# A change to a kernel

A Trainium2 kernel in Tile. Each change is traced through the code before it is run; then its result is given, and at the end why.

## The inputs

From the reference program:

~~~python
kernel_name = 'mk_gnn_preln_d4_gnn_r16_1c521f'
~~~

The reference program's inputs, by name, type and shape:

~~~text
x: float32 [3125, 256]
src: int32 [103125]
dst: int32 [103125]
edge_attr_18: float32 [103125, 18]
edge_attr_64: float32 [103125, 64]
edge_type_8: int32 [103125]
edge_weight: float32 [103125]
L0_gnn_Wqkv: float32 [256, 512]
L0_gnn_bqkv: float32 [512]
L0_gnn_Wk_rpe: float32 [18, 128]
L0_gnn_bk_rpe: float32 [128]
L0_gnn_Wq_rpe: float32 [18, 128]
L0_gnn_bq_rpe: float32 [128]
L1_gnn_Wq: float32 [256, 256]
L1_gnn_bq: float32 [256]
L1_gnn_Wk: float32 [256, 256]
L1_gnn_bk: float32 [256]
L1_gnn_Wv: float32 [256, 256]
L1_gnn_bv: float32 [256]
L1_gnn_We: float32 [64, 32]
L1_gnn_be: float32 [32]
L1_gnn_Wo: float32 [256, 256]
L1_gnn_bo: float32 [256]
L1_gnn_ln1_g: float32 [256]
L1_gnn_ln1_b: float32 [256]
L1_gnn_ln2_g: float32 [256]
L1_gnn_ln2_b: float32 [256]
L1_gnn_W1: float32 [256, 1024]
L1_gnn_b1: float32 [1024]
L1_gnn_W2: float32 [1024, 256]
L1_gnn_b2: float32 [256]
L1_gnn_alpha: float32 [1]
L1_gnn_beta: float32 [1]
L2_gnn_weight: float32 [8, 256, 256]
L2_gnn_gamma: float32 [256]
L2_gnn_beta: float32 [256]
L3_gnn_W: float32 [256, 256]
L3_gnn_attn_l: float32 [4, 64]
L3_gnn_attn_r: float32 [4, 64]
L3_gnn_bias: float32 [256]
~~~

## The kernel

This version passes the check below. Parts that the changes do not touch are left out, as marked.

~~~python
import numpy as np
import concourse.bacc as bacc
import concourse.bass as bass
import concourse.tile as tile
from concourse import mybir
from concourse.bass_utils import run_bass_kernel_spmd
F32 = mybir.dt.float32
F32R = mybir.dt.float32r
BF16 = mybir.dt.bfloat16
I32 = mybir.dt.int32
I16 = mybir.dt.int16
AF = mybir.ActivationFunctionType
OP = mybir.AluOpType
AX = mybir.AxisListType
PSUM = bass.MemoryType.PSUM
DRAM = bass.MemoryType.DRAM
N, E, D = 3125, 103125, 256
NB, B = 125, 25
CT = 34
CAP = 128 * CT
EP = E + CAP
HT = 806
BIG = 1.0e30
RW = 400
def run(steps):
    while True:
        try:
# ... lines 28 to 33 stand in the diff
        self.behind = []
# ... lines 35 to 80 stand in the diff
        else:
            for k in range(2):
                nc.scalar.activation(t[:, k], p[:, k], AF.Identity, scale=gb[:, 0, k:k + 1], bias=gb[:, 1, k:k + 1])
        return t
    def project(self, out, xT, w, c0, c1):
        nc = self.nc
        for k in range(2):
            nc.tensor.matmul(out, lhsT=xT[:, k], rhs=w[:, k, c0:c1], start=k == 0, stop=k == 1)
    def split(self, hilo, x):
        nc = self.nc
        nc.scalar.copy(hilo[:, 0], x)
        nc.vector.tensor_sub(hilo[:, 1], x, hilo[:, 0].bitcast(F32))
    def split3(self, pool, parts, x, scale=1.0):
        nc = self.nc
        r = pool.tile(list(x.shape), F32, name="s3")
        nc.scalar.activation(parts[:, 0], x, AF.Copy, scale=scale)
        nc.vector.scalar_tensor_tensor(r, x, scale, parts[:, 0], op0=OP.mult, op1=OP.subtract)
        nc.scalar.copy(parts[:, 1], r)
        nc.vector.tensor_sub(parts[:, 2], r, parts[:, 1])
    def bcast_row(self, t, src):
        P, n = t.shape
        self.nc.sync.dma_start(t, bass.AP(tensor=src.tensor, offset=src.offset, ap=[[0, P], [1, n]]))
# ... lines 103 to 109 left out
    def run(self, upto=4):
        tc, nc = self.tc, self.nc
        with self.pool("const", 1) as self.c, self.pool("dram", 1, DRAM) as self.d:
# ... lines 113 to 121 left out
            with cmp.Else():
# ... lines 123 to 130 left out
                else:
                    self.nc.sync.dma_start(self.O["out"], (self.X1, self.X2, self.X3)[upto - 1])
    def constants(self):
# ... lines 134 to 136 left out
                       allow_small_or_imprecise_dtypes=True)
        self.iota_p = c.tile([128, 1], F32, name="iota_p")
        nc.gpsimd.iota(self.iota_p, pattern=[[0, 1]], base=0, channel_multiplier=1,
                       allow_small_or_imprecise_dtypes=True)
        self.iota_n = c.tile([128, B + 1], F32, name="iota_n")
        nc.gpsimd.iota(self.iota_n, pattern=[[NB, B + 1]], base=0, channel_multiplier=0,
                       allow_small_or_imprecise_dtypes=True)
        self.ident = c.tile([128, 128], F32, name="ident")
        nc.vector.tensor_scalar(self.ident, self.iota_f, self.iota_p, None, op0=OP.is_equal)
        self.identb = c.tile([128, 128], BF16, name="identb")
        nc.vector.tensor_copy(self.identb, self.ident)
        self.ones = c.tile([128, 128], F32, name="ones")
# ... lines 149 to 154 stand in the diff
        self.S0 = c.tile([NB, B], F32, name="S0")
        self.mid = c.tile([NB, B], F32, name="mid")
        self.half = c.tile([NB, B], F32, name="half")
    def memory(self):
        d = self.d
        self.T0kv = d.tile([N, 2, 384], F32, name="T0kv")
        self.T0q = d.tile([N, 3, 128], BF16, name="T0q")
        self.R = d.tile([EP, RW], F32, name="R")
        self.EPD = d.tile([B, 128, CT, 32], F32, name="EPD")
        self.X1 = d.tile([N, D], F32, name="X1")
        self.H1 = d.tile([N, D], F32, name="H1")
        self.T1q = d.tile([N, 2, D], F32, name="T1q")
# ... lines 167 to 176 left out
        self.srcD = d.tile(sh, I32, name="srcD")
        self.ixD = d.tile(sh, I32, name="ixD")
# ... lines 179 to 183 left out
        self.BD = d.tile([B, 2], I32, name="BD")
        self.BS = d.tile([B, 2], I32, name="BS")
# ... lines 186 to 188 left out
    def offset(self, row, b, eng=None):
        eng = eng or self.nc.sync
        if len(self.behind) > 1 and eng is self.nc.sync:
# ... lines 192 to 198 left out
    def prologue(self, a, w, ps):
        tc, nc, I = self.tc, self.nc, self.I
        dg = a.tile([128, HT], I32, name="dg")
        nc.sync.dma_start(dg, I["dst"][:128 * HT].rearrange("(p t) -> p t", p=128))
        sg = a.tile([128, HT], I32, name="sg")
        nc.scalar.dma_start(sg, I["src"][:128 * HT].rearrange("(p t) -> p t", p=128))
        dn = a.tile([128, HT], I32, name="dn")
# ... lines 206 to 210 left out
        for b in range(1, B + 1):
            if b % 2:
                j = w.tile([128, HT], F32, name="j")
                nc.vector.tensor_scalar(j, dg, float(NB * b), 0.0, op0=OP.is_lt, op1=OP.add,
# ... lines 215 to 220 left out
        nc.vector.tensor_scalar(ev[:, 0], ev[:, 1], 0.5, HT / 2.0, op0=OP.mult, op1=OP.add)
# ... lines 222 to 225 left out
        meta = a.tile([128, B, CT, 3], I32, name="meta")
# ... lines 227 to 232 left out
        G = 31
        ni = a.tile([128, NB, G], BF16, name="ni")
        nc.gpsimd.iota(ni, pattern=[[1, NB], [0, G]], base=0, channel_multiplier=0,
                       allow_small_or_imprecise_dtypes=True)
        hi = a.tile([128, HT], I32, name="hi")
        nc.vector.tensor_scalar(hi, sg, -62.0, 1.0 / NB, op0=OP.add, op1=OP.mult)
        lo = a.tile([128, HT], BF16, name="lo")
        nc.vector.scalar_tensor_tensor(lo, hi, -float(NB), sg, op0=OP.mult, op1=OP.add)
# ... lines 241 to 243 left out
        for g in range(HT // G):
            gs = slice(g * G, (g + 1) * G)
            oh = w.tile([128, B, G], BF16, name="oh")
            nc.vector.tensor_tensor(oh, hf[:, None, gs].to_broadcast([128, B, G]), ni[:, :B], op=OP.is_equal)
            ol = w.tile([128, NB, G], BF16, name="ol")
            nc.vector.tensor_tensor(ol, lo[:, None, gs].to_broadcast([128, NB, G]), ni, op=OP.is_equal)
            for u in range(G):
                t = g * G + u
                nc.tensor.matmul(ph, lhsT=ol[:, :, u], rhs=oh[:, :, u], start=t == 0, stop=t == HT - 1)
        H = a.tile([NB, B], F32, name="H")
        nc.vector.tensor_copy(H, ph)
        above = a.tile([128, 128], F32, name="above")
        nc.vector.tensor_scalar(above, self.iota_f, self.iota_p, None, op0=OP.is_gt)
# ... lines 257 to 261 left out
        nc.vector.tensor_tensor_scan(inc[:, 1:], self.ones[:NB, :B], pt[:, 1], 0.0,
                                     op0=OP.mult, op1=OP.add)
        nc.vector.tensor_add(self.S0, inc[:, :B], pt[:, 0])
        nc.vector.tensor_copy(self.rp_src, inc[0:1])
        nc.vector.tensor_scalar(self.half, H, 0.5, -0.5, op0=OP.mult, op1=OP.add)
# ... lines 267 to 269 left out
        nc.vector.scalar_tensor_tensor(j, dn, 0.0, dg, op0=OP.add, op1=OP.is_lt, accum_out=un)
# ... lines 271 to 274 left out
        nc.vector.tensor_scalar(u[:, 3:4], u[:, 0:1], -1.0, 1.0, op0=OP.mult, op1=OP.add)
        for k, rp, bd in ((1, self.rp_dst, self.BD), (2, self.rp_src, self.BS)):
            cn = a.tile([1, B], F32, name="cn%d" % k)
            nc.vector.tensor_sub(cn, rp[:, 1:], rp[:, :B])
            nc.vector.tensor_scalar(cn, cn, CAP + 0.5, 0.0, op0=OP.is_gt, op1=OP.add,
                                    accum_out=u[:, k:k + 1])
            bi = a.tile([1, B, 2], I32, name="bi%d" % k)
            nc.vector.tensor_scalar(bi[:, :, 0], rp[:, :B], -63.5, 1.0 / 128, op0=OP.add, op1=OP.mult)
            nc.vector.tensor_scalar(bi[:, :, 1], rp[:, 1:], 63.5, 1.0 / 128, op0=OP.add, op1=OP.mult)
            if k == 1:
                nc.vector.tensor_scalar_mul(bi, bi, u[:, 3:4])
                uh = a.tile([1, 1], F32, name="uh")
                nc.vector.tensor_scalar_mul(uh, u[:, 0:1], float(HT))
# ... lines 288 to 313 left out
        nc.vector.scalar_tensor_tensor(bad, dl, NB - 0.5, b2, op0=OP.is_gt, op1=OP.add)
        chi = a.tile(sh, I32, name="chi")
        nc.vector.tensor_scalar(chi, src, -62.0, 1.0 / NB, op0=OP.add, op1=OP.mult)
# ... lines 317 to 319 left out
        nc.vector.scalar_tensor_tensor(clo, chi, -float(NB), src, op0=OP.mult, op1=OP.add)
        nc.vector.scalar_tensor_tensor(clo, bad, 1000.0, clo, op0=OP.mult, op1=OP.add)
        clb = a.tile(sh, BF16, name="clb")
        nc.vector.tensor_copy(clb, clo)
        nc.vector.tensor_scalar_mul(bad, bad, float(1 << 20))
        si = a.tile(sh, I32, name="si")
        nc.vector.tensor_copy(si, src)
        ix = a.tile(sh, I32, name="ix")
        nc.vector.scalar_tensor_tensor(ix, src, 8.0, rel, op0=OP.mult, op1=OP.add)
# ... lines 329 to 331 left out
        for nm, t, r in (("r0", dl, self.DLR), ("r1", clo, self.LOR)):
            q = a.tile([CT, B, 128], BF16, name=nm)
# ... lines 334 to 340 left out
    def l0_tables(self, a, l, pp):
        nc, I = self.nc, self.I
# ... lines 343 to 346 left out
        for b in range(B):
            sl = slice(b * NB, (b + 1) * NB)
            x = l.tile([NB, D], F32, name="x")
            nc.sync.dma_start(x, I["x"][sl])
            h = l.tile([NB, D], F32, name="h")
            run(self.norm(l, x, h, AF.Relu))
# ... lines 353 to 361 left out
            nc.sync.dma_start(self.T0kv[sl], kv2.bitcast(F32))
            nc.scalar.dma_start(self.T0q[sl], q3)
# ... lines 364 to 368 left out
    def onehot_edges(self, pool, ids, t0, t1, name):
        n = t1 - t0
        o = pool.tile([128, n, NB], F32, name=name)
        self.nc.vector.tensor_tensor(
            o, ids[:, t0:t1, None].to_broadcast([128, n, NB]),
            self.iota_f[:, None, :NB].to_broadcast([128, n, NB]), op=OP.is_equal)
        return o
    def onehot_act(self, pool, neg, t0, t1, name):
        nc = self.nc
        o = pool.tile([128, t1 - t0, NB], F32, name=name)
        for t in range(t0, t1):
            nc.scalar.activation(o[:, t - t0], self.iota_f[:, :NB], AF.Abs, bias=neg[:, t:t + 1])
        nc.scalar.activation(o, o, AF.Relu, bias=self.ones[:, 0:1], scale=-1.0)
        return o
    def l0_edges(self):
        tc, nc, I = self.tc, self.nc, self.I
        with (self.pool("e0", 1) as c, self.pool("ew", 2) as w, self.pool("er", 3) as w3,
# ... lines 386 to 411 left out
            nc.vector.tensor_scalar(mask, self.iota_f, self.iota_p, -2.0, op0=OP.is_le, op1=OP.mult)
# ... lines 413 to 419 left out
            for b in range(B):
                sl = slice(b * NB, (b + 1) * NB)
                v = self.offset(self.rp_dst, b)
                ea = c.tile([19, CAP], F32, name="ea")
                self.behind.append(nc.sync.dma_start(ea, I["ea18"][:, bass.ds(v, CAP)]))
                nc.sync.dma_start(e64[0:65], I["ea64"][:, bass.ds(v, CAP)])
                kv = w.tile([NB, 2, 384], F32R, name="kv")
                nc.sync.dma_start(kv.bitcast(F32), self.T0kv[sl])
# ... lines 428 to 434 left out
                oh = w.tile([128, B, CT], BF16, name="oh")
                nc.vector.tensor_tensor(oh, hi[:, b, None].to_broadcast([128, B, CT]), nit[:, :B], op=OP.is_equal)
                Xn = c.tile([NB, B, CT + 1], F32, name="Xn")
                for g in range(2):
                    p = ps1.tile([128, 17, B], F32, name="sm", bufs=2)
                    for u in range(17):
                        t = g * 17 + u
                        nc.tensor.matmul(p[:NB, u], lhsT=ol[:, :, t], rhs=oh[:, :, t], start=True, stop=True)
                    nc.scalar.copy(Xn[:, :, 1 + g * 17:18 + g * 17].rearrange("p h t -> p t h"), p[:NB])
                nc.vector.tensor_copy(Xn[:, :, 0], self.S0 if X is None else X[:, :, CT])
                X = w.tile([NB, B, CT + 1], F32, name="X")
                f = "p h t -> p (h t)"
                nc.vector.tensor_tensor_scan(X.rearrange(f), keep[:NB].rearrange(f), Xn.rearrange(f), 0.0,
                                             op0=OP.mult, op1=OP.add)
# ... lines 449 to 452 left out
                for t0 in range(0, CT, 4):
# ... lines 454 to 460 left out
                    nc.scalar.activation(m[:, :n], p[:, :n], AF.Relu)
                    q = ps1.tile([128, 17, B], F32, name="sm", bufs=2)
                    for i in range(n):
                        nc.tensor.matmul(q[:, i], lhsT=m[:, i], rhs=oh[:, :, t0 + i], start=True, stop=True)
                    nc.vector.tensor_mul(m2[:, 0, t0:t0 + n], q[:, :n],
                                         oh[:, :, t0:t0 + n].rearrange("p h t -> p t h"))
                for g in range(2):
                    p = ps1.tile([128, 17, B], F32, name="sm", bufs=2)
# ... lines 469 to 473 left out
                    nc.vector.tensor_mul(m2[:, 1, g * 17:(g + 1) * 17], p,
                                         oh[:, :, g * 17:(g + 1) * 17].rearrange("p h t -> p t h"))
# ... lines 476 to 478 left out
                pos = w.tile([128, CT], I32, name="pos")
# ... lines 480 to 518 left out
    def pipeline(self, first, second, between=None):
        last = None
        for b in range(B):
            state = first(b)
            if last is None:
# ... lines 524 to 528 left out
    def seg_masks(self, w, ps, ids, H):
        nc = self.nc
        d = w.tile([128, CT + 1], F32, name="d")
        nc.vector.memset(d[:, 0:CT + 1:CT], -BIG)
        dt = w.tile([128, CT - 1], F32, name="dt")
        nc.vector.tensor_tensor(dt, ids[:, 1:], ids[:, :-1], op=OP.not_equal)
        yield
        nc.vector.tensor_scalar_mul(d[:, 1:CT], dt, -BIG)
        yield
        nf = w.tile([128, H, CT], F32, name="nf")
        nc.scalar.copy(nf, d[:, None, 0:CT].to_broadcast([128, H, CT]))
        nb = w.tile([128, H, CT], F32, name="nb")
        nc.scalar.copy(nb, d[:, None, 1:CT + 1].to_broadcast([128, H, CT]))
# ... lines 542 to 552 stand in the diff
        nc.vector.tensor_tensor(et, si[:, 1:], si[:, :-1], op=OP.not_equal)
        yield
        nc.vector.tensor_scalar_mul(e[:, 1:256], et, -BIG)
        return nf, nb, e
    def seg_shift(self, w, ps, sc, masks, H):
        nc = self.nc
        nf, nb, e = masks
        def scan(name, neg, x, back, shape):
            o = w.tile(shape, F32, name=name)
            f = "p a b -> p (a b)"
            of, nf_, xf = ((t.rearrange(f) if len(t.shape) == 3 else t) for t in (o, neg, x))
            if back:
                of, nf_, xf = of[:, ::-1], nf_[:, ::-1], xf[:, ::-1]
            nc.vector.tensor_tensor_scan(of, nf_, xf, -BIG, op0=OP.add, op1=OP.max)
            return o
        s3 = [128, H, CT]
        F = scan("F", nf, sc, False, s3)
        yield
        G = scan("G", nb, F, True, s3)
        yield
# ... lines 573 to 582 stand in the diff
        yield
        g2 = G2.rearrange("h (p k) -> h k p", k=2)
# ... lines 585 to 591 stand in the diff
        yield
        G = scan("G", nb, F, True, s3)
        yield
        nc.vector.tensor_sub(sc, sc, G)
    def l0_attend(self):
        tc, nc, I = self.tc, self.nc, self.I
        GS = [(t, min(t + 4, CT)) for t in range(0, CT, 4)]
        with (self.pool("a1", 1) as a1, self.pool("aw", 2) as w, self.pool("ao", 3) as ohp,
              self.pool("arow", 12) as rw, self.pool("af", 1) as f,
              self.pool("aq", 2, PSUM) as pq, self.pool("ap", 1, PSUM) as ps):
            self.l1_weights(a1)
            ic = a1.tile([NB, CT, 128], F32, name="ic")
# ... lines 604 to 607 left out
            for b in range(B):
                sl = slice(b * NB, (b + 1) * NB)
# ... lines 610 to 612 left out
                self.behind.append(nc.sync.dma_start(q, self.T0q[sl]))
                rows, ohs = [], []
                sc = w.tile([128, 16, CT], F32, name="sc")
                pi = ps.tile([128, CT], F32, name="pi")
                for t0, t1 in GS:
# ... lines 618 to 620 left out
                    rows.append(r)
                    far = ohp.tile([NB, n, 128], F32, name="far")
                    nc.scalar.activation(far, ic[:, t0:t1], AF.Abs, bias=nmid[:, b:b + 1])
                    oht = ohp.tile([NB, n, 128], BF16, name="oht")
                    nc.vector.tensor_scalar(oht, far, self.half[:, b:b + 1], None, op0=OP.is_le)
                    p = pq.tile([128, n, 128], F32, name="p")
                    for u in range(n):
                        nc.tensor.matmul(pi[:, t0 + u:t0 + u + 1], lhsT=oht[:, u], rhs=self.next[:NB],
# ... lines 629 to 636 left out
                ids = w.tile([128, CT], F32, name="ids")
                nc.vector.tensor_scalar_add(ids, pi, -1.0)
                run(self.seg_shift(w, ps, sc, run(self.seg_masks(w, ps, ids, 16)), 16))
                agg = ps.tile([NB, 272], F32, name="agg")
                for g, ((t0, t1), r) in enumerate(zip(GS, rows)):
                    n = t1 - t0
                    nc.scalar.activation(r[:, :, 384:400], sc[:, :, t0:t1].rearrange("p h t -> p t h"), AF.Exp)
                    oh = self.onehot_edges(ohp, ids, t0, t1, "oh")
                    vv = r[:, :, 128:384].rearrange("p t (h d) -> p t h d", h=16)
                    eng = nc.gpsimd if g % 5 in (1, 3) else nc.vector
                    eng.tensor_tensor(vv, vv, r[:, :, 384:400, None].to_broadcast([128, n, 16, 16]), op=OP.mult)
                    for u in range(n):
                        t = t0 + u
                        nc.tensor.matmul(agg, lhsT=oh[:, u], rhs=r[:, u, 128:400], start=t == 0, stop=t == CT - 1)
                run(self.l0_finish(f, ps, agg, sl))
    def l1_weights(self, pool):
        nc, I = self.nc, self.I
# ... lines 654 to 659 left out
    def l0_finish(self, w, ps, agg, sl):
        nc, I = self.nc, self.I
        den = w.tile([NB, 16], F32, name="den")
        nc.vector.tensor_scalar_add(den, agg[:, 256:272], 1e-16)
# ... lines 664 to 667 left out
        nc.sync.dma_start(x, I["x"][sl])
        o = w.tile([NB, D], F32, name="o")
        nc.vector.tensor_mul(o.rearrange("p (h d) -> p h d", h=16),
                             agg[:, 0:256].rearrange("p (h d) -> p h d", h=16),
# ... lines 672 to 674 left out
        nc.sync.dma_start(self.X1[sl], x)
        yield
        h = w.tile([NB, D], F32, name="h")
        yield from self.norm(w, x, h, AF.Relu)
        yield
        nc.sync.dma_start(self.H1[sl], h)
        g = w.tile([NB, D], F32, name="g")
        yield from self.norm(w, h, g, AF.Identity)
        yield
        gT = yield from self.transpose(w, ps, g, "gT", self.ln1)
        yield
        p = ps.tile([NB, 512], F32, name="fp")
        self.project(p, gT, self.w1, 256, 768)
# ... lines 688 to 694 left out
        nc.sync.dma_start(self.T1kv[sl], kv.rearrange("p k n -> p (k n)")[:, 0:520])
        p = ps.tile([NB, 512], F32, name="fp")
        self.project(p[:, :256], gT, self.w1, 0, 256)
        yield
        yield
        y = w.tile([NB, 256], F32, name="y")
        nc.vector.tensor_add(y, p[:, :256], self.b1[:, :256])
        yield
        nc.scalar.mul(y, y, 32.0 ** -0.5)
        yield
        q2 = w.tile([NB, 2, 256], F32R, name="q2_")
        self.split(q2, y)
# ... lines 707 to 712 stand in the diff
              self.pool("bf", 1) as f, self.pool("bs", 1) as sg,
              self.pool("bq", 3, PSUM) as pq, self.pool("bp", 1, PSUM) as ps, tc.manual_schedule()):
            src = self.keep(a1, self.srcD, I32, "src")
            ring = a1.tile([128, M, L, 264], F32, name="ring")
            flat = ring.rearrange("p m l c -> p m (l c)")
            blocks, hot, qs = {}, {}, {}
            def slot(k):
                return 2 * k % M, L - 2 - 2 * k // M % (L - 1)
            def load(b):
                ew = w.tile([128, CT], F32, name="ew", bufs=3)
                nc.sync.dma_start(ew, self.ewD[:, b])
                ids = w.tile([128, CT], F32, name="ids", bufs=3)
                nc.sync.dma_start(ids, self.dlD[:, b])
                q = w.tile([NB, 2, D], F32R, name="q")
                nc.sync.dma_start(q.bitcast(F32), self.T1q[b * NB:(b + 1) * NB])
                ep = w.tile([128, CT, 32], F32, name="ep")
                nc.sync.dma_start(ep, self.EPD[b])
# ... lines 730 to 739 stand in the diff
                nc.gpsimd.indirect_dma_start(
                    out=flat[:, m0 + u, l0 * 264:l0 * 264 + 520], out_offset=None, in_=self.T1kv,
                    in_offset=bass.IndirectOffsetOnAxis(ap=src[:, b, 2 * g + u:2 * g + u + 1], axis=0))
            def onehot(k):
                hot[k // 2] = self.rows_of(w, self.DLR, 0, 2 * k, min(2 * k + 4, B * CT), "ohr")
            def expand(k):
                b, g = divmod(k, G)
                if k % 2 == 0:
                    r = hot.pop(k // 2)
                    oht = w.tile(list(r.shape), F32R, name="oht")
                    nc.vector.tensor_scalar(oht, r, self.iota_p[:NB], None, op0=OP.is_equal)
                    hot["now"] = oht
# ... lines 752 to 758 left out
            def score(k, part):
                b, g = divmod(k, G)
# ... lines 761 to 767 left out
                elif part == 1:
# ... lines 769 to 771 left out
            def before(b):
                ids, neg = blocks[b][1], blocks[b][4]
                nc.vector.tensor_scalar_mul(neg, ids, -1.0)
                masks[b] = yield from self.seg_masks(sg, ps, ids, 8)
            def rest(b):
                ew, ids, _, _, neg, sc = blocks.pop(b)
                nc.vector.tensor_mul(sc, sc, ew[:, None].to_broadcast([128, 8, CT]))
                yield
                yield from self.seg_shift(sg, ps, sc, masks.pop(b), 8)
                agg = ps.tile([NB, 264], F32, name="agg")
                vs, ohs = {}, {}
                def early(g):
# ... lines 784 to 790 stand in the diff
                    vv = v[:, :, 0:D].rearrange("p t (h d) -> p t h d", h=8)
                    eng = nc.gpsimd if g % 2 else nc.vector
                    eng.tensor_tensor(vv, vv, v[:, :, D:264, None].to_broadcast([128, 2, 8, 32]), op=OP.mult)
                def add(g):
# ... lines 795 to 814 stand in the diff
                    load(0)
                elif (k + 10) % G == 0 and 0 < (k + 10) // G < B:
                    load((k + 10) // G)
                if 0 <= k + 6 < K and k % 2 == 0:
                    onehot(k + 6)
                for u in range(2):
                    if 0 <= k + 4 < K:
                        gather(k + 4, u)
                    if u == 0 and 0 <= k + 3 < K:
# ... lines 824 to 837 stand in the diff
        self.wo = pool.tile([128, 2, D], F32, name="wo")
        self.load_w(self.wo, I["L1_gnn_Wo"])
        self.wa = pool.tile([128, 2, 1024], F32, name="wa")
        self.load_w(self.wa, I["L1_gnn_W1"])
        self.wb = pool.tile([128, 8, D], F32, name="wb")
        self.load_w(self.wb, I["L1_gnn_W2"])
        self.wr = pool.tile([128, 2, 8, D], F32, name="wr")
        for k in range(2):
            nc.scalar.dma_start(self.wr[:, k], I["L2_gnn_weight"][:, k * 128:(k + 1) * 128].rearrange("r p n -> p r n"))
        self.ba = pool.tile([128, 8], F32, name="ba")
        nc.sync.dma_start(self.ba, I["L1_gnn_b1"].rearrange("(k p) -> p k", p=128))
        self.bo = pool.tile([NB, D], F32, name="bo")
        self.bcast_row(self.bo, I["L1_gnn_bo"])
        self.bb = pool.tile([NB, D], F32, name="bb")
        self.bcast_row(self.bb, I["L1_gnn_b2"])
        self.ln2 = self.columns(pool, "ln2", I["L1_gnn_ln2_g"], I["L1_gnn_ln2_b"])
# ... lines 854 to 865 stand in the diff
        nc.vector.reciprocal(den, den)
        yield
        o = w.tile([NB, D], F32, name="o")
# ... lines 869 to 881 stand in the diff
        nc.vector.scalar_tensor_tensor(h, t, self.ab[:, 0:1], h, op0=OP.mult, op1=OP.add)
        yield
        g = w.tile([NB, D], F32, name="g")
        yield from self.norm(w, h, g, AF.Identity)
        yield
        gT = yield from self.transpose(w, ps, g, "gT", self.ln2)
        yield
        a = w.tile([128, 8, NB], F32, name="a")
        for j in range(2):
            p = ps.tile([128, 4, 128], F32, name="fp")
            for i in range(4):
                m = j * 4 + i
                for k in range(2):
                    nc.tensor.matmul(p[:, i, :NB], lhsT=self.wa[:, k, m * 128:(m + 1) * 128], rhs=gT[:, k],
                                     start=k == 0, stop=k == 1)
                if i == 1:
                    yield
            yield
            yield
            for i in range(4):
                m = j * 4 + i
                nc.scalar.activation(a[:, m], p[:, i, :NB], AF.Gelu, bias=self.ba[:, m:m + 1])
        yield
        p = ps.tile([NB, 512], F32, name="fp")
        for m in range(8):
# ... lines 907 to 913 stand in the diff
        nc.vector.scalar_tensor_tensor(h, t, self.ab[:, 1:2], h, op0=OP.mult, op1=OP.add)
# ... lines 915 to 933 stand in the diff
    def l2(self):
        tc, nc, I = self.tc, self.nc, self.I
        with (self.pool("c1", 1) as a1, self.pool("cg", 24) as gp, self.pool("coh", 3) as ohp,
              self.pool("cw", 3) as w, self.pool("cp", 2, PSUM) as ps, self.pool("cq", 1, PSUM) as pq):
            ix = self.keep(a1, self.ixD, I32, "ix")
            dl = self.keep(a1, self.dlD, F32, "dl")
            for b in range(B):
                sl = slice(b * NB, (b + 1) * NB)
                agg = ps.tile([NB, D], F32, name="agg")
                for t in range(CT):
                    if t % 17 == 0:
                        oh = self.onehot_edges(ohp, dl[:, b], t, t + 17, "oh")
# ... lines 946 to 949 left out
                    nc.tensor.matmul(agg, lhsT=oh[:, t % 17], rhs=r, start=t == 0, stop=t == CT - 1)
                s = w.tile([NB, D], F32, name="s")
                nc.scalar.copy(s, agg)
                nc.sync.dma_start(self.AGG[sl], s)
            self.l2_finish(a1, w, ps, pq)
    def l2_finish(self, a1, w, ps, pq):
        nc, I = self.nc, self.I
# ... lines 957 to 961 left out
        gb = self.columns(a1, "gb", I["L2_gnn_gamma"], I["L2_gnn_beta"])
        aggs = a1.tile([NB, B, D], F32, name="aggs")
        nc.sync.dma_start(aggs, self.AGG.rearrange("(b p) n -> p b n", p=NB))
        st = a1.tile([128, 2, B, 6], F32, name="st")
        for b in range(B):
            p = ps.tile([128, 2, NB], F32, name="tp")
            for k in range(2):
                nc.tensor.transpose(p[:, k], aggs[:, b, k * 128:(k + 1) * 128], self.ident[:NB, :NB])
                nc.vector.bn_stats(st[:, k, b], p[:, k])
        ss = a1.tile([128, 2, 2], F32, name="ss")
        for k in range(2):
            mv = w.tile([128, 2], F32, name="mv2")
            nc.vector.bn_aggr(mv, st[:, k].rearrange("p b s -> p (b s)"))
            rs, nm = run(self.rstd(w, mv, 128))
            nc.vector.tensor_mul(ss[:, 0, k:k + 1], rs, gb[:, 0, k:k + 1])
            nc.vector.scalar_tensor_tensor(ss[:, 1, k:k + 1], mv[:, 0:1], -1.0, ss[:, 0, k:k + 1],
                                           op0=OP.mult, op1=OP.mult)
            nc.vector.tensor_add(ss[:, 1, k:k + 1], ss[:, 1, k:k + 1], gb[:, 1, k:k + 1])
# ... lines 980 to 986 left out
        for b in range(B):
            sl = slice(b * NB, (b + 1) * NB)
            x = w.tile([NB, D], F32, name="x")
            nc.sync.dma_start(x, self.X2[sl])
# ... lines 991 to 994 left out
            nc.sync.dma_start(self.X3[sl], x)
            h = w.tile([NB, D], F32, name="h")
            run(self.norm(w, x, h, AF.Relu))
            hT = run(self.transpose(w, ps, h, "hT"))
            p = ps.tile([NB, D], F32, name="agg")
# ... lines 1000 to 1009 left out
            nc.sync.dma_start(self.T3[sl], f)
            nc.scalar.dma_start(self.T3r[sl], e3)
# ... lines 1012 to 1014 left out
    def l3(self):
        tc, nc, I = self.tc, self.nc, self.I
        with (self.pool("d1", 1) as a1, self.pool("dg", 3) as gp, self.pool("do", 4) as ohp,
              self.pool("dw", 2) as w, self.pool("dp", 2, PSUM) as ps):
            self.l3_weights(a1)
            src = self.keep(a1, self.srcD, I32, "src")
            dl = self.keep(a1, self.dlD, F32, "dl")
            for b in range(B):
                sl = slice(b * NB, (b + 1) * NB)
# ... lines 1024 to 1026 left out
                nc.sync.dma_start(er, self.T3r[sl])
                ids = dl[:, b]
# ... lines 1029 to 1040 left out
                nc.vector.scalar_tensor_tensor(sc.rearrange("p h t -> p t h"), z, 0.2, z, op0=OP.mult, op1=OP.max)
                run(self.seg_shift(w, ps, sc, run(self.seg_masks(w, ps, ids, 4)), 4))
                nc.scalar.activation(f[:, :, D:260], sc.rearrange("p h t -> p t h"), AF.Exp)
                agg = ps.tile([NB, 260], F32, name="agg")
                for t0 in range(0, CT, 2):
                    oh = self.onehot_edges(ohp, ids, t0, t0 + 2, "oh")
                    vv = f[:, t0:t0 + 2, 0:D].rearrange("p t (h d) -> p t h d", h=4)
                    nc.vector.tensor_mul(vv, vv, f[:, t0:t0 + 2, D:260, None].to_broadcast([128, 2, 4, 64]))
                    for u in range(2):
                        t = t0 + u
                        nc.tensor.matmul(agg, lhsT=oh[:, u], rhs=f[:, t], start=t == 0, stop=t == CT - 1)
                run(self.l3_finish(w, ps, agg, sl))
    def l3_finish(self, w, ps, agg, sl):
        nc = self.nc
        den = w.tile([NB, 4], F32, name="den")
        nc.vector.tensor_scalar_max(den, agg[:, D:260], 1e-30)
        nc.vector.reciprocal(den, den)
        x = w.tile([NB, D], F32, name="x")
        nc.sync.dma_start(x, self.X3[sl])
        o = w.tile([NB, D], F32, name="o")
        nc.vector.tensor_mul(o.rearrange("p (h d) -> p h d", h=4),
                             agg[:, 0:D].rearrange("p (h d) -> p h d", h=4),
# ... lines 1063 to 1065 left out
        nc.vector.tensor_add(x, x, o)
        nc.sync.dma_start(self.O["out"][sl], x)
    def general(self):
        tc, nc, I = self.tc, self.nc, self.I
        with (self.pool("g1", 1) as c, self.pool("gw", 1) as w,
              self.pool("gp", 1, PSUM) as ps):
            self.g_setup(c)
            S = c.tile([NB, B], F32, name="S")
            nc.vector.tensor_copy(S, self.S0)
            with tc.For_i(0, B, 1) as b:
                t0, t1 = self.g_bounds(c, self.BD, b)
                with tc.For_i(t0, t1, 1) as j:
# ... lines 1078 to 1084 stand in the diff
                  self.pool("gp", 1, PSUM) as ps):
                self.g_setup(c)
                if weights:
                    weights(c)
                acc = c.tile([NB, 272], F32, name="acc")
                with tc.For_i(0, B, 1) as b:
                    sl = bass.ds(b * NB, NB)
                    t0, t1 = self.g_bounds(c, bounds, b)
                    nc.vector.memset(acc, 0.0)
                    if H:
                        mx = c.tile([NB, H], F32, name="mx")
                        nc.vector.memset(mx, -BIG)
                        with tc.For_i(t0, t1, 1) as j:
                            sc, _, oh, oht = tile_(w, ps, b, j)
                            self.g_max(w, ps, sc, oht, mx, H)
                    with tc.For_i(t0, t1, 1) as j:
                        if H:
                            sc, msg, oh, oht = tile_(w, ps, b, j)
# ... lines 1103 to 1109 left out
                        else:
                            msg, oh = tile_(w, ps, b, j)
                        p = ps.tile([128, 272], F32, name="q")
                        nc.tensor.matmul(p[:NB, :D + H], lhsT=oh, rhs=msg[:, :D + H], start=True, stop=True)
                        nc.vector.tensor_add(acc[:, :D + H], acc[:, :D + H], p[:NB, :D + H])
                    if finish:
                        run(finish(f, ps, acc, sl))
                    else:
                        nc.sync.dma_start(self.AGG[sl], acc[:, :D])
# ... lines 1119 to 1134 left out
    def g_bounds(self, c, bounds, b):
        nc = self.nc
        t = c.tile([1, 2], I32, name="bd")
# ... lines 1138 to 1143 left out
    def g_ints(self, w, k, j, name):
        t = w.tile([128, 1], I32, name=name)
        self.nc.sync.dma_start(t, self.I["meta"][bass.ds(j * 128, 128), k:k + 1])
        return t
    def g_ids(self, w, b, j):
        di = self.g_ints(w, 1, j, "di")
        ids = w.tile([128, 1], F32, name="ids")
        self.nc.vector.tensor_sub(ids, di, self.g_base(w, b))
        return ids
    def g_transpose(self, w, ps, x, K, dt, name):
        p = ps.tile([128, 128], F32, name="t")
        self.nc.tensor.transpose(p[:K], x, self.ident)
        t = w.tile([K, 128], dt, name=name)
        self.nc.scalar.copy(t, p[:K])
        return t
    def g_onehot(self, w, ps, ids):
        oh = w.tile([128, NB], F32, name="oh")
        self.nc.vector.tensor_scalar(oh, self.iota_f[:, :NB], ids, None, op0=OP.is_equal)
        return oh, self.g_transpose(w, ps, oh, NB, F32, "oht")
# ... lines 1163 to 1172 left out
    def g_l0_edges(self, w, ps, b, j, S):
        nc = self.nc
        ids = self.g_ids(w, b, j)
        bad = w.tile([128, 1], F32, name="bad")
        nc.vector.tensor_scalar(bad, ids, 0.0, None, op0=OP.is_lt)
        nc.vector.scalar_tensor_tensor(bad, ids, NB - 0.5, bad, op0=OP.is_gt, op1=OP.add)
# ... lines 1179 to 1181 left out
        hi = w.tile([128, 1], I32, name="hi")
        nc.vector.tensor_scalar(hi, si, -62.0, 1.0 / NB, op0=OP.add, op1=OP.mult)
# ... lines 1184 to 1186 left out
        nc.vector.scalar_tensor_tensor(lo, hi, -float(NB), si, op0=OP.mult, op1=OP.add)
        nc.vector.scalar_tensor_tensor(lo, bad, 1000.0, lo, op0=OP.mult, op1=OP.add)
        sm = w.tile([128, 1], F32, name="sm")
        nc.vector.scalar_tensor_tensor(sm, bad, 8192.0, sf, op0=OP.mult, op1=OP.add)
# ... lines 1191 to 1197 left out
        nc.vector.scalar_tensor_tensor(m, p[:, :B], 1.0, ohh, op0=OP.mult, op1=OP.mult, accum_out=rk[:, 0:1])
# ... lines 1199 to 1201 left out
        nc.vector.scalar_tensor_tensor(m2, t, sm, self.below, op0=OP.is_equal, op1=OP.mult, accum_out=rk[:, 1:2])
        nc.vector.scalar_tensor_tensor(rk[:, 1:2], bad, float(1 << 20), rk[:, 1:2], op0=OP.mult, op1=OP.add)
        pos = w.tile([128, 1], I32, name="pos")
# ... lines 1205 to 1214 left out
        oh, oht = self.g_onehot(w, ps, ids)
# ... lines 1216 to 1225 left out
    def g_l0_tile(self, w, ps, b, j):
# ... lines 1227 to 1240 left out
        oh = w.tile([128, NB], F32, name="oh")
        nc.scalar.copy(oh, p[:, :NB])
# ... lines 1243 to 1248 left out
        return sc, r[:, 128:RW], oh, oht
# ... lines 1250 to 1254 left out
    def g_l1_tile(self, w, ps, b, j):
        nc = self.nc
        ids = self.g_ids(w, b, j)
        kv = self.g_gather(w, self.T1kv, self.g_ints(w, 0, j, "si"), 520, 528)
        ea = w.tile([65, 128], F32, name="ea")
        nc.sync.dma_start(ea, self.I["ea64"][:, bass.ds(j * 128, 128)])
        ew = w.tile([128, 1], F32, name="ew")
        nc.sync.dma_start(ew, self.I["ew"][bass.ds(j * 128, 128)].rearrange("(p o) -> p o", o=1))
        ep = ps.tile([128, 32], F32, name="a")
        nc.tensor.matmul(ep, lhsT=ea, rhs=self.We, start=True, stop=True)
        oh, oht = self.g_onehot(w, ps, ids)
        q = self.g_expand(w, ps, oht, self.T1q, b, D, 2, F32R, "q")
        k3 = kv[:, 0:D].rearrange("p (h d) -> p h d", h=8)
        nc.vector.tensor_add(k3, k3, ep[:, None].to_broadcast([128, 8, 32]))
        nc.vector.tensor_mul(kv[:, 0:D], kv[:, 0:D], q)
        sc = w.tile([128, 8], F32, name="sc")
# ... lines 1271 to 1276 stand in the diff
        ix = w.tile([128, 1], I32, name="ix")
        nc.vector.scalar_tensor_tensor(ix, self.g_ints(w, 0, j, "si"), 8.0, self.g_ints(w, 2, j, "ri"),
                                       op0=OP.mult, op1=OP.add)
        return self.g_gather(w, self.T2, ix, D, D), self.g_onehot(w, ps, ids)[0]
    def g_l3_tile(self, w, ps, b, j):
        nc = self.nc
        ids = self.g_ids(w, b, j)
        f = self.g_gather(w, self.T3, self.g_ints(w, 0, j, "si"), 260, 260)
        oh, oht = self.g_onehot(w, ps, ids)
        er = self.g_expand(w, ps, oht, self.T3r, b, 4, 3, BF16, "er")
        z = w.tile([128, 4], F32, name="z")
        nc.vector.tensor_add(z, f[:, D:260], er)
        sc = w.tile([128, 4], F32, name="sc")
        nc.vector.scalar_tensor_tensor(sc, z, 0.2, z, op0=OP.mult, op1=OP.max)
        return sc, f, oh, oht
    def g_max(self, w, ps, sc, oht, mx, H):
        nc = self.nc
        pen = w.tile([NB, 128], F32, name="pen")
        nc.vector.tensor_scalar(pen, oht, -1.0, BIG, op0=OP.add, op1=OP.mult)
# ... lines 1296 to 1325 left out
def kernel(**inputs):
    arrays = host(inputs)
    nc = bacc.Bacc("TRN2", target_bir_lowering=False, num_devices=1)
    I = {k: nc.dram_tensor(k, v.shape, mybir.dt.from_np(v.dtype), kind="ExternalInput").ap()
# ... lines 1330 to 1334 left out
~~~

## The check

Each version is built for the chip and then run in the instruction-level simulator with its race detector on. The run must end, and the outputs must be finite and agree with the reference within bounds. A version can fail by a data race, a semaphore race, a deadlock, NaN or inf, wrong values, a read of memory that it has not written, or a refusal by the build. The simulator fills memory that was never written with NaN and refuses most reads of bytes that still belong to an earlier tile. Tile gives a tile its slot at its first write; tiles of one tag take their slots in the order in which the code first writes them, while other ready work may be reordered; a deadlock over slots is found when the kernel is built. The race detector takes semaphore waits and drains, with what follows from them, as order. Queue order serves between TensorE's matmuls and transposes, except in the row-tile case below; on another engine it does not order a compute instruction's write after an earlier compute instruction's read, whatever the distance. It also counts as data races, when nothing orders them, two engines on one PSUM bank and 32-partition quadrant, reads included; two matmuls from different row tiles of one tiling mode into one bank and quadrant; and two Pool instructions in which different Q7 cores both read or both write the same 16 partitions, the cores being counted from each operand's start partition. A wait on an engine's compute instruction covers its earlier compute instructions. Most reads of SBUF or PSUM bytes last written under another tensor's name are refused, padding included.

## Change 1, to the kernel above

~~~diff
--- before.py
+++ after.py
@@ -28,6 +28,15 @@
             next(steps)
         except StopIteration as e:
             return e.value
+class Active:
+    def __init__(self):
+        self.steps = []
+    def add(self, steps, first=False):
+        self.steps.insert(0 if first else len(self.steps), steps)
+    def advance(self):
+        for a in list(self.steps):
+            if next(a, 0) is not None:
+                self.steps.remove(a)
 class Gnn:
     def __init__(self, tc, I, O):
         self.tc, self.nc, self.I, self.O = tc, tc.nc, I, O
@@ -35,46 +44,37 @@
     def pool(self, name, bufs, space=None):
         return (self.tc.tile_pool(name=name, bufs=bufs, space=space) if space
                 else self.tc.tile_pool(name=name, bufs=bufs))
-    def rstd(self, pool, mv, P=NB):
-        nc = self.nc
-        ve = pool.tile([P, 1], F32, name="ve")
+    def rstd(self, pool, mv, P=NB, tag=""):
+        nc = self.nc
+        ve = pool.tile([P, 1], F32, name=tag + "ve")
         nc.vector.tensor_scalar_add(ve, mv[:, 1:2], 1e-5)
         yield
-        g = pool.tile([P, 1], I32, name="gi")
-        nc.vector.tensor_scalar(g, ve.bitcast(I32), 1, None, op0=OP.logical_shift_right)
-        yield
-        y = pool.tile([P, 1], F32, name="gy")
-        nc.vector.tensor_scalar(y.bitcast(I32), g, -1.0, float(0x5f3759df), op0=OP.mult, op1=OP.add)
-        nc.vector.tensor_scalar_mul(ve, ve, 0.5)
-        for _ in range(3):
+        rs = pool.tile([P, 1], F32, name=tag + "rs")
+        nc.gpsimd.tensor_tensor(rs, ve, self.mhalf[:P], op=OP.pow)
+        yield from self.pause(3)
+        nm = pool.tile([P, 1], F32, name=tag + "nm")
+        nc.vector.scalar_tensor_tensor(nm, mv[:, 0:1], -1.0, rs, op0=OP.mult, op1=OP.mult)
+        return rs, nm
+    def pause(self, n):
+        for _ in range(n):
             yield
-            q = pool.tile([P, 1], F32, name="gq")
-            nc.vector.scalar_tensor_tensor(q, y, ve, y, op0=OP.mult, op1=OP.mult)
-            yield
-            nc.vector.scalar_tensor_tensor(y, q, -1.5, y, op0=OP.add, op1=OP.mult)
-        yield
-        nm = pool.tile([P, 1], F32, name="nm")
-        nc.vector.tensor_mul(nm, mv[:, 0:1], y)
-        rs = pool.tile([P, 1], F32, name="rs")
-        nc.vector.tensor_scalar_mul(rs, y, -1.0)
-        return rs, nm
-    def norm(self, pool, x, out, func):
-        nc = self.nc
-        st = pool.tile([NB, 6], F32, name="st")
+    def norm(self, pool, x, out, func, tag=""):
+        nc = self.nc
+        st = pool.tile([NB, 6], F32, name=tag + "st")
         nc.vector.bn_stats(st, x)
         yield
-        mv = pool.tile([NB, 2], F32, name="mv")
+        mv = pool.tile([NB, 2], F32, name=tag + "mv")
         nc.vector.bn_aggr(mv, st)
         yield
-        rs, nm = yield from self.rstd(pool, mv)
+        rs, nm = yield from self.rstd(pool, mv, NB, tag)
         yield
         nc.scalar.activation(out, x, func, bias=nm, scale=rs)
-    def transpose(self, pool, ps, x, name, gb=None):
-        nc = self.nc
-        p = ps.tile([128, 2, NB], F32, name="tp")
+    def transpose(self, pool, ps, x, name, gb=None, tag="tp"):
+        nc = self.nc
+        p = ps.tile([128, 2, NB], F32, name=tag)
         for k in range(2):
             nc.tensor.transpose(p[:, k], x[:, k * 128:(k + 1) * 128], self.ident[:NB, :NB])
-        yield
+        yield from self.pause(2)
         t = pool.tile([128, 2, NB], F32, name=name)
         if gb is None:
             nc.scalar.copy(t, p)
@@ -149,6 +149,8 @@
         nc.vector.memset(self.ones, 1.0)
         self.next = c.tile([128, 1], BF16, name="next")
         nc.vector.tensor_scalar_add(self.next, self.iota_p, 1.0)
+        self.mhalf = c.tile([128, 1], F32, name="mhalf")
+        nc.vector.memset(self.mhalf, -0.5)
         self.flag = c.tile([1, 1], I32, name="flag")
         self.rp_dst = c.tile([1, B + 1], I32, name="rp_dst")
         self.rp_src = c.tile([1, B + 1], I32, name="rp_src")
@@ -542,11 +544,11 @@
         p = ps.tile([H, 2, 128], F32, name="sp")
         nc.tensor.transpose(p[:, 0], ids[:, 0:1].to_broadcast([128, H]), self.ident)
         nc.tensor.transpose(p[:, 1], ids[:, CT - 1:CT].to_broadcast([128, H]), self.ident)
-        yield
+        yield from self.pause(3)
         si = w.tile([H, 128, 2], F32, name="si")
         nc.scalar.copy(si, p.rearrange("h k p -> h p k"))
         si = si.rearrange("h p k -> h (p k)")
-        yield
+        yield from self.pause(3)
         e = w.tile([H, 257], F32, name="e")
         nc.vector.memset(e[:, 0:257:256], -BIG)
         et = w.tile([H, 255], F32, name="et")
@@ -573,10 +575,10 @@
         p = ps.tile([H, 2, 128], F32, name="sp")
         nc.tensor.transpose(p[:, 0], G[:, :, 0], self.ident)
         nc.tensor.transpose(p[:, 1], G[:, :, CT - 1], self.ident)
-        yield
+        yield from self.pause(2)
         q = w.tile([H, 128, 2], F32, name="q2")
         nc.scalar.copy(q, p.rearrange("h k p -> h p k"))
-        yield
+        yield from self.pause(2)
         F2 = scan("F2", e[:, 0:256], q, False, [H, 256])
         yield
         G2 = scan("G2", e[:, 1:257], F2, True, [H, 256])
@@ -585,7 +587,7 @@
         r = ps.tile([128, 2, H], F32, name="sp")
         for k in range(2):
             nc.tensor.transpose(r[:, k], g2[:, k], self.ident[:H, :H])
-        yield
+        yield from self.pause(2)
         nc.scalar.copy(G[:, :, 0:CT:CT - 1], r.rearrange("p k h -> p h k"))
         yield
         F = scan("F", nf, G, False, s3)
@@ -707,6 +709,8 @@
         nc.sync.dma_start(self.T1q[sl], q2.bitcast(F32))
     def l1(self):
         tc, nc, I = self.tc, self.nc, self.I
+        LM, LA = 1, 1
+        WAIT = 25
         M, L = 12, 8
         G = CT // 2
         with (self.pool("b1", 1) as a1, self.pool("bw", 2) as w, self.pool("bo", 5) as ohp,
@@ -730,10 +734,6 @@
                 neg = w.tile([128, CT], F32, name="neg")
                 sc = w.tile([128, 8, CT], F32, name="sc")
                 blocks[b] = ew, ids, q, ep, neg, sc
-            def advance():
-                for a in list(active):
-                    if next(a, 0) is not None:
-                        active.remove(a)
             def gather(k, u):
                 m0, l0 = slot(k)
                 b, g = divmod(k, G)
@@ -784,7 +784,8 @@
                     m0, l0 = slot(b * G + g)
                     v = ring[:, m0:m0 + 2, l0 + 1]
                     nc.scalar.activation(v[:, :, D:264], sc[:, :, 2 * g:2 * g + 2].rearrange("p h t -> p t h"), AF.Exp)
-                    ohs[g] = self.onehot_act(ohp, neg, 2 * g, 2 * g + 2, "oh")
+                    ohs[g] = (self.onehot_act(ohp, neg, 2 * g, 2 * g + 2, "oh") if g % 9 < 9 else
+                              self.onehot_edges(ohp, ids, 2 * g, 2 * g + 2, "oh"))
                     vs[g] = v
                 def multiply(g):
                     v = vs[g]
@@ -795,20 +796,26 @@
                     v, oh = vs.pop(g), ohs.pop(g)
                     for u in range(2):
                         nc.tensor.matmul(agg, lhsT=oh[:, u], rhs=v[:, u], start=g + u == 0, stop=g == G - 1 and u == 1)
-                for g in range(G + 2):
+                for g in range(G + LM + LA):
                     if g < G:
                         early(g)
+                    if g % 8:
+                        yield
+                    if LM <= g < G + LM:
+                        multiply(g - LM)
+                    if g >= LM + LA:
+                        add(g - LM - LA)
                     yield
-                    if 0 < g <= G:
-                        multiply(g - 1)
-                    if g > 1:
-                        add(g - 2)
-                    yield
-                active.append(self.l1_finish(f, ps, agg, slice(b * NB, (b + 1) * NB)))
+                active.add(finish(agg, b))
+            def finish(agg, b):
+                sl = slice(b * NB, (b + 1) * NB)
+                yield from self.pause(2)
+                x = yield from self.l1_finish(f, ps, agg, sl, min(WAIT, 1 + 8 * (B - 1 - b)))
+                active.add(self.l2_table(f, ps, sl, x))
             K = B * G
-            masks, active = {}, []
+            masks, active = {}, Active()
             k = -6
-            while k < K or active:
+            while k < K or active.steps:
                 if k == 0:
                     self.l1_finish_weights(a1)
                 if k == -6:
@@ -824,14 +831,14 @@
                         expand(k + 3)
                     if 0 <= k + 1 - u < K:
                         score(k + 1 - u, u)
-                    advance()
+                    active.advance()
                 if 0 <= k - 1 < K:
                     score(k - 1, 2)
                     if k % G == 0:
-                        active.insert(0, rest(k // G - 1))
-                    elif k % G == G - 9:
-                        active.append(before(k // G))
-                advance()
+                        active.add(rest(k // G - 1), True)
+                    elif k % G == G - 10:
+                        active.add(before(k // G))
+                active.advance()
                 k += 1
     def l1_finish_weights(self, pool):
         nc, I = self.nc, self.I
@@ -854,12 +861,8 @@
         self.ab = pool.tile([NB, 2], F32, name="ab")
         self.bcast_row(self.ab[:, 0:1], I["L1_gnn_alpha"])
         self.bcast_row(self.ab[:, 1:2], I["L1_gnn_beta"])
-    def l1_finish(self, w, ps, agg, sl):
-        nc = self.nc
-        h = w.tile([NB, D], F32, name="h")
-        nc.sync.dma_start(h, self.H1[sl])
-        x = w.tile([NB, D], F32, name="x")
-        nc.sync.dma_start(x, self.X1[sl])
+    def l1_finish(self, w, ps, agg, sl, wait=1):
+        nc = self.nc
         den = w.tile([NB, 8], F32, name="den")
         nc.vector.tensor_scalar_max(den, agg[:, D:264], 1e-30)
         yield
@@ -869,13 +872,16 @@
         nc.vector.tensor_mul(o.rearrange("p (h d) -> p h d", h=8),
                              agg[:, 0:D].rearrange("p (h d) -> p h d", h=8),
                              den[:, :, None].to_broadcast([NB, 8, 32]))
-        yield
+        yield from self.pause(wait)
+        h = w.tile([NB, D], F32, name="h")
+        nc.sync.dma_start(h, self.H1[sl])
+        x = w.tile([NB, D], F32, name="x", bufs=2)
+        nc.sync.dma_start(x, self.X1[sl])
         oT = yield from self.transpose(w, ps, o, "oT")
         yield
         p = ps.tile([NB, 512], F32, name="fp")
         self.project(p[:, :D], oT, self.wo, 0, D)
-        yield
-        yield
+        yield from self.pause(5)
         t = w.tile([NB, D], F32, name="t")
         nc.vector.tensor_add(t, p[:, :D], self.bo)
         yield
@@ -907,7 +913,7 @@
             nc.tensor.matmul(p[:, :D], lhsT=a[:, m], rhs=self.wb[:, m], start=m == 0, stop=m == 7)
             if m % 2:
                 yield
-        yield
+        yield from self.pause(3)
         t = w.tile([NB, D], F32, name="t")
         nc.vector.tensor_add(t, p[:, :D], self.bb)
         yield
@@ -915,19 +921,21 @@
         yield
         nc.vector.tensor_add(x, x, h)
         nc.sync.dma_start(self.X2[sl], x)
-        yield
-        g = w.tile([NB, D], F32, name="g")
-        yield from self.norm(w, x, g, AF.Relu)
-        yield
-        gT = yield from self.transpose(w, ps, g, "gT")
+        return x
+    def l2_table(self, w, ps, sl, x):
+        nc = self.nc
+        g = w.tile([NB, D], F32, name="g2")
+        yield from self.norm(w, x, g, AF.Relu, "2")
+        yield from self.pause(2)
+        gT = yield from self.transpose(w, ps, g, "gT2", None, "fp2")
         yield
         T2 = self.T2.rearrange("(p r) n -> p r n", r=8)
         for j in range(4):
-            p = ps.tile([NB, 2, D], F32, name="fp")
+            p = ps.tile([NB, 2, D], F32, name="fp2")
             for k in range(2):
                 nc.tensor.matmul(p, lhsT=gT[:, k], rhs=self.wr[:, k, 2 * j:2 * j + 2], start=k == 0, stop=k == 1)
                 yield
-            yield
+            yield from self.pause(2)
             y = w.tile([NB, 2, D], F32, name="y", bufs=2)
             nc.scalar.copy(y, p)
             nc.sync.dma_start(T2[sl, 2 * j:2 * j + 2], y)
@@ -1078,7 +1086,7 @@
                     self.g_l0_edges(w, ps, b, j, S)
         for H, dv, bounds, tile_, finish, weights in (
                 (16, 16, self.BS, self.g_l0_tile, self.l0_finish, self.l1_weights),
-                (8, 32, self.BD, self.g_l1_tile, self.l1_finish, self.l1_finish_weights),
+                (8, 32, self.BD, self.g_l1_tile, self.g_l1_finish, self.l1_finish_weights),
                 (0, 0, self.BD, self.g_l2_tile, None, None),
                 (4, 64, self.BD, self.g_l3_tile, self.l3_finish, self.l3_weights)):
             with (self.pool("g1", 1) as c, self.pool("gw", 1) as w, self.pool("gf", 1) as f,
@@ -1271,6 +1279,9 @@
         nc.vector.reduce_sum(sc, k3, axis=AX.X)
         nc.vector.tensor_scalar_mul(sc, sc, ew)
         return sc, kv[:, 264:528], oh, oht
+    def g_l1_finish(self, w, ps, acc, sl):
+        x = yield from self.l1_finish(w, ps, acc, sl)
+        yield from self.l2_table(w, ps, sl, x)
     def g_l2_tile(self, w, ps, b, j):
         nc = self.nc
         ids = self.g_ids(w, b, j)
~~~

### Trace

1. Hunks in order.
- `class Active`: list of generators; replaces the local `advance` and the list `active`.
- `rstd`: tags `gi`, `gy`, `gq` go; one Pool `pow` writes `rs`, reading `ve` and `self.mhalf`; `nm` is recomputed; tags take a prefix.
- `pause`; `norm` takes a prefix; `transpose` takes a PSUM tag and one more yield.
- `constants`: `mhalf` [128,1] F32 in the const pool.
- `seg_masks`, `seg_shift`: more yields around the `sp` tiles.
- `l1`: `LM, LA = 1, 1`, `WAIT = 25`; conditional one-hot; fewer yields in the g loop; `finish`; `before` moves from G-9 to G-10.
- `l1_finish`: `h`, `x` load later, `x` has `bufs=2`, and it returns `x`; the rest becomes `l2_table` with tags `g2`, `gT2`, `fp2`, `2st`, `2mv`, `2ve`, `2rs`, `2nm`.
- `general`: `g_l1_finish` chains both.

2. Is the sign of `rs` and `nm` kept? Before, each of three steps `(q - 1.5) * y` flipped the sign, so y ended negative; `rs = -y` was positive and `nm = mean * y` was -mean·rs. Now `rs = (var + 1e-5) ** -0.5` and `nm = mean * -1 * rs`. Both agree. The base is at least about 1e-5, so no NaN arises. In `l2_finish`, P = 128 and `self.mhalf[:P]` has 128 rows; elsewhere P = 125.

3. Is the Pool operand set legal? `rs`, `ve`, `mhalf` are all SBUF F32 with one start partition; the Trainium skill forbids GpSimd PSUM, which none of them uses, and lists `TENSOR_TENSOR` among its work. It does not say whether `pow` is served there, so a small risk stays. `mhalf` is written by `nc.vector.memset(self.mhalf, -0.5)` in `constants`, in the same pool as `ident`. The visible neighbouring Pool multiplies start at partition 0 as well, so core k keeps its 16 partitions. `ve` to `rs` to `nm` crosses engines through tracked tiles.

4. Generator protocol: `next(a, 0)` gives None on a yield and 0 (the default) on a return, whatever value is returned. The copy `list(self.steps)` makes a generator added during a pass start in the next pass. `active` is bound before `rest` or `finish` first runs. `x = yield from self.l1_finish(...)` receives `return x`.

5. `l1` uses `tc.manual_schedule()`, so code order matters: do tiles with one buffer overlap between blocks? There are three advances per k and 17 k per block, so 51 per block. Count from the pass in which `rest(b)` starts as 1. Yields: one after the `sc` product, then 13 in `seg_shift` (2 scans, 2, 2, 2 scans, 2, 1, 2 scans) give 14. The g loop runs 19 trips at 2 yields, minus g = 0, 8, 16: 35. Total 49, so `rest` ends in pass 50; `rest(b+1)` starts in 52. No two overlap.

6. `agg` (one bank): `finish` first steps in 51, pauses in 51 and 52, takes the max in 53, the reciprocal in 54, and reads `agg` for `o` in 55. `rest(b+1)` first writes its `agg` in `add(0)` at g = 2: 51 + 15 + 3 + 1 = pass 70. Closed by 55 < 70.

7. `den`, `o`, `h`: `den` last serves in 55, next written in 104. `o` is written in 55; with wait 25 the transposes read it in 80; the next `o` is in 106. `h` and `x` load in 80; `tp` copy 82; `fp` project 83; pause 5; add 88; `h` update 89; norm 90 to 97; second `tp` 98 to 100; Gelu parts 101 to 107; last `fp` matmuls 108 to 111; pause; add 115; `h` 116; `x` add 117. The next `h` load is in 131.

8. Tail: waits are 25, 17, 9, 1 for b = 21 to 24. Each step shortens the spacing to 51 - 8 = 43. The `h` life is about 37 passes (80 to 117), so block 22 loads in 123, after 117. Block 24 loads at 107 on block 23's count, whose `h` ends in 101. The same margin serves `fp`, `tp`, `t` and `a`, so no cycle over these slots appears.

9. `l2_table` starts in 118: statistics 118, 119, `2ve` 120, `pow` 121, `2nm` 124, activation 125, `fp2` transposes 127, copy 129, then four trips of about five passes, ending near 150. The next starts in 169, or 161 in the tail. It overlaps the next block's `l1_finish`; could that clash? Its tags are separate (`fp2`, `g2`, `gT2`, the `2` prefix), and the shared `x` is last read in 125 while the next `x` loads in 131 or 123. In the tail 123 < 125, and `bufs=2` covers exactly that; the one after is another 43 later. `y` is used by `l2_table` alone.

10. `sp` and masks: `before(b)` is added at k % 17 = 7, that is 21 passes after `rest(b-1)` began. `rest` reads its last `sp` near pass 11 or 12 and the masks by 14 or 15. `before` starts in 22, writes `nf` near 24 and `sp` there, reads `sp` near 27, ends near 31, well before `rest(b)` in 52, which pops `masks[b]`. `ids` and `neg` are there since `load` ran 10 k before the block.

11. Ring: `slot(k)` has 6 row pairs and 7 levels. The values at level l0+1 are overwritten earliest by slot k+36, gathered at iteration k+32. Value 17b is read by `add(0)` in pass 19 of `rest(b)`, iteration 17b+23, before 17b+32. Value 17b+16 is read in pass 49, iteration 17b+33, before 17b+48. Each margin is at least nine iterations.
The loop body: `multiply(g-1)` for g = 1..17 and `add(g-2)` for g = 2..18 are the old ranges. At g = 0, 8, 16 only a yield is missing; `early(g)` still precedes. `g % 9 < 9` is always true, so `onehot_edges` never runs there. The `oh` lifetime stays three trips under five buffers.

12. PSUM count in `l1`: pool `bp` has `sp`, `agg`, `tp`, `fp` and now `fp2`, five banks; [125,2,256] F32 is exactly 2 KiB. Pool `bq` has 3 buffers; with one tag the sum is 8 of 8. The expand and score lines are left out, but two tags in `bq` would already make 6 + 4 = 10 in the passing kernel. An unseen sixth tag in `bp` cannot be excluded.
In `general`, the printed tags are `q`, `t`, `a`, `tp`, `fp`, now `fp2`: six, with `g_expand` and `g_max` unprinted. In the pools' SBUF the growth is about 3 KiB per partition (extra `x`, `g2`, `gT2`), small; the total cannot be formed.

13. Moved loads: `H1` and `X1` were written in the earlier phase, and `h` is first used nine passes after its load with a tracked dependency. `T2` rows and `X2` are still written for every `sl`, in the loop `while k < K or active.steps`, which drains all late generators. `g_l1_finish` uses wait 1 and runs `l2_table` straight after; in this sequential code each one-buffer tag has its last use before its next first write, so it leaves no slot cycle.

14. Weighing: no certain fault was found. The riskiest access is the tail load of `x` while the earlier `x` is still read by `l2_table`; `name="x", bufs=2` closes it. The remaining doubts are the eighth PSUM bank and `pow` on Pool, both build refusals if they fail. The forecast is that it passes.

Verdict before the run: it passes the check (chance of passing: 80 in 100).

### Result

The version passed the check.

## Why change 1 passed

A near version deadlocked:

~~~text
DeadlockException: Deadlock detected!
Tile h_47468 (needed by I-47469, InstDMACopy from kernel.py::877) is waiting for a slot of tag 'h' (without tag= or offset=, a tile's tag is its name) of pool 'bf' (bufs=1); all of that tag's slots are held by h_47237.
Tile fp_47488 (needed by I-47489, InstMatmult from kernel.py::88) is waiting for a slot of tag 'fp' (without tag= or offset=, a tile's tag is its name) of pool 'bp' (bufs=1); all of that tag's slots are held by fp_47477.
If the tiles on a line above must be live at the same time, raise bufs= for their tag or give some of them another tag.
  line 1343, in kernel: with tile.TileContext(nc) as tc:
~~~

From that version to this one:

~~~diff
--- before.py
+++ after.py
@@ -811,5 +811,5 @@
                 sl = slice(b * NB, (b + 1) * NB)
                 yield from self.pause(2)
-                x = yield from self.l1_finish(f, ps, agg, sl, WAIT if b < B - 2 else 1)
+                x = yield from self.l1_finish(f, ps, agg, sl, min(WAIT, 1 + 8 * (B - 1 - b)))
                 active.add(self.l2_table(f, ps, sl, x))
             K = B * G
~~~

The easiest break is the slot of `h` in pool `bf` (one buffer) at the last blocks. `tc.manual_schedule()` keeps each engine's code order, so a block's `h` load written before the previous block's last use of `h` can deadlock, if that last use stands behind work that waits for the load. Counted in passes from `rest(b)`, with `WAIT` 25, `h` loads in 80 and is last read in 117, a life of 37. `rest` starts every 51 passes.

`min(WAIT, 1 + 8 * (B - 1 - b))` gives 25, 17, 9, 1 for b = 21 to 24, so the spacing falls only to 51 - 8 = 43, more than 37. Block 22 loads in 123 on block 21's count.

In the near version, `WAIT if b < B - 2 else 1` drops from 25 at b = 22 to 1 at b = 23. The spacing is 51 - 24 = 27: block 23 loads `h` in 107 while block 22 needs its own until 117. This fits `h_47468` waiting on `h_47237`. Block 23's `fp` projection then falls in 110, between block 22's `fp` matmuls of 108 to 111, which fits `fp_47488` waiting on `fp_47477`. The blocks are inferred from the counts; the message names only tiles. The rule comes from the message: a tile waits for a slot of its tag, here with one buffer. In the passing version the next `fp` starts in 126, after the read in 115.

The trace in hindsight. The forecast was right. Step 8 decided it: "Each step shortens the spacing to 51 - 8 = 43" against a life of 37, the very margin that the near version lost.

Step 9 is false in "four trips of about five passes, ending near 150": a trip has two yields in the `k` loop and `pause(2)`, four passes, so from 130 the last copy falls in 146. The conclusion stands.

Step 14 named the `x` load as riskiest; the near run failed on `h` and `fp`, which step 8 had closed.

Step 12's bank sum and step 3's `pow` on Pool rested on left-out lines or a guess; the pass settles both for the build and simulator. `pow` on a chip: not run.

To carry over. When a change alters the delay of staggered generators that share one-buffer tags under a manual schedule, compare the smallest spacing between consecutive blocks, the tail included, with each tag's life from first write to last read; a delay that drops in one step shortens the spacing by the whole drop.
